# A change to a kernel

A Trainium2 kernel in Tile for eight cores. Each change is traced through the code before it is run; then its result is given, and at the end why.

## The inputs

From the reference program:

~~~python
kernel_name = 'mk_adj_resnorm_d2_adj_r2_974245'
_drawn_inputs = setup_float32
def setup_float32(seed: int=0):
    np.random.seed(seed)
    _w = jnp.asarray
    def _rec_inputs():
        import jax
        import jax.numpy as jnp
        _gk = jax.random.key(0)
        x = -0.0005207 + 1.001 * jax.random.normal(jax.random.fold_in(_gk, 1), (8192, 128), jnp.float32)
        _a = jax.random.bernoulli(jax.random.fold_in(_gk, 2), 0.000244141, (8192, 8192))
        _a = jnp.logical_or(_a, jnp.eye(8192, dtype=bool))
        _af = _a.astype(jnp.float32)
        _af = _af * jax.random.uniform(jax.random.fold_in(_gk, 3), (8192, 8192), jnp.float32, 0.05, 1)
        adj = _af
        return (x, adj)
    x, adj = _rec_inputs()
    def _L0_gnn_setup():
        import jax, jax.numpy as jnp
        import numpy as np
        ALPHA = 0.1
        N, F = (8192, 128)
        key = jax.random.key(0)
        k1, k2, k3 = jax.random.split(key, 3)
        x = jax.random.normal(k1, (N, F), dtype=jnp.float32)
        adj = jax.random.uniform(k2, (N, N), dtype=jnp.float32)
        h = jax.random.normal(k3, (N, F), dtype=jnp.float32)
        return {'x': x, 'adj': adj, 'h': h}
    _L0_gnn_all = _L0_gnn_setup()
    _L0_gnn_in = {k: v for k, v in _L0_gnn_all.items() if k in ('h',)}
    del _L0_gnn_all
    def _L1_gnn_setup():
        import jax, jax.numpy as jnp
        import numpy as np
        N = 6144
        F_IN = 128
        F_OUT = 128
        key = jax.random.key(0)
        k1, k2, k3, k4, k5, k6, k7 = jax.random.split(key, 7)
        stdv = 1.0 / np.sqrt(F_OUT)
        return {'feats': jax.random.normal(k1, (N, F_IN), dtype=jnp.float32), 'node_adj': jax.random.normal(k2, (N, N), dtype=jnp.float32), 'edge_adj': jax.random.normal(k3, (N, N), dtype=jnp.float32), 'node_weight': jax.random.uniform(k4, (2 * F_IN, F_OUT), dtype=jnp.float32, minval=-stdv, maxval=stdv), 'node_bias': jax.random.uniform(k5, (F_OUT,), dtype=jnp.float32, minval=-stdv, maxval=stdv), 'edge_weight': jax.random.uniform(k6, (F_IN, F_OUT), dtype=jnp.float32, minval=-stdv, maxval=stdv), 'edge_bias': jax.random.uniform(k7, (F_OUT,), dtype=jnp.float32, minval=-stdv, maxval=stdv)}
    _L1_gnn_all = _L1_gnn_setup()
    _L1_gnn_in = {k: v for k, v in _L1_gnn_all.items() if k in ('node_weight', 'node_bias', 'edge_weight', 'edge_bias')}
    del _L1_gnn_all
    return {'x': x, 'adj': adj, 'L0_gnn_h': _L0_gnn_in['h'], 'L1_gnn_node_weight': _L1_gnn_in['node_weight'], 'L1_gnn_node_bias': _L1_gnn_in['node_bias'], 'L1_gnn_edge_weight': _L1_gnn_in['edge_weight'], 'L1_gnn_edge_bias': _L1_gnn_in['edge_bias']}
def setup_float32(seed=0):
    import zlib
    import numpy as np
    out = dict(_drawn_inputs(seed))
    spreads = {}
    factors = {}
    for name, (base, spread) in spreads.items():
        noise = np.random.default_rng([zlib.crc32(name.encode()), seed]).standard_normal(out[name].shape)
        drawn = base * np.exp(spread * noise) if base else spread * noise
        out[name] = jnp.asarray(drawn.astype(out[name].dtype))
    for name, factor in factors.items():
        out[name] = (out[name] * factor).astype(out[name].dtype)
    return out
def setup_inputs():
    return {k: jnp.asarray(v).astype(jnp.bfloat16) for k, v in setup_float32(0).items()}
~~~

## The kernel

This version passes the check below.

~~~python
import contextlib
import numpy as np
import concourse.bass as bass
from concourse import mybir
from concourse.masks import make_identity
BF = mybir.dt.bfloat16
F32 = mybir.dt.float32
U32 = mybir.dt.uint32
ALU = mybir.AluOpType
ACT = mybir.ActivationFunctionType
ET = mybir.EngineType
GROUP = [list(range(8))]
IU = [(0, 0, 128), (1, 0, 128), (2, 0, 128), (3, 0, 96), (3, 96, 128)]
JU = [[0], [1], [2], [3], [4, 5], [6, 7]]
def input_shard_spec():
    s = ("core_a", "core_b", "hbm")
    return {"adj": (s, None), "L0_gnn_h": (s, None)}
def kernel(tc, ins, outs):
    nc = tc.nc
    x, adj, h = ins["x"], ins["adj"], ins["L0_gnn_h"]
    wn, bn = ins["L1_gnn_node_weight"], ins["L1_gnn_node_bias"]
    we, be = ins["L1_gnn_edge_weight"], ins["L1_gnn_edge_bias"]
    out = outs[0]
    V, S, T, G = nc.vector, nc.scalar, nc.tensor, nc.gpsimd
    pid = nc.sync.partition_id()
    adj_v = adj.rearrange("(g r k) (q m) -> k g q r m", g=4, r=32, k=8, q=4, m=2048)
    x_v = x.rearrange("(p c k) f -> p c (k f)", c=8, p=128, k=8)
    out_v = out.rearrange("(c p k) f -> p c k f", c=8, p=128, k=8)
    with contextlib.ExitStack() as es:
        const = es.enter_context(tc.sbuf_pool(name="const", bufs=1))
        xgp = es.enter_context(tc.sbuf_pool(name="xg", bufs=1))
        work = es.enter_context(tc.sbuf_pool(name="work", bufs=1))
        zps = es.enter_context(tc.psum_pool(name="zp", bufs=2))
        accs = es.enter_context(tc.psum_pool(name="acc", bufs=1))
        sgA = es.enter_context(tc.sbuf_pool(name="sgA", bufs=4))
        raw_stack = contextlib.ExitStack()
        rawp = raw_stack.enter_context(tc.sbuf_pool(name="raw", bufs=1))
        adjT = [const.tile([128, 8, 4, 256, 2], BF, name=f"adjT{u}") for u in range(4)]
        adjT32 = [t[:].rearrange("p c b i e -> p (c b i e)").bitcast(U32).rearrange(
            "p (cb g r) -> p cb g r", cb=32, g=8) for t in adjT]
        xs = xgp.tile([128, 8, 1024], BF, name="xs", offset=0)
        x1l = const.tile([128, 8, 128], BF, name="x1l")
        x1g = [const.tile([128, 8, len(ks), 128], BF, name=f"x1g{u}") for u, ks in enumerate(JU)]
        lh = const.tile([128, 2, 8, 128], BF, name="lh")
        res = const.tile([128, 8, 128], BF, name="res")
        wp_t = const.tile([128, 128], BF, name="wp")
        wn_t = const.tile([128, 128], BF, name="wn")
        we_t = const.tile([128, 128], BF, name="we")
        bias = const.tile([128, 2, 128], BF, name="bias")
        warm = const.tile([128, 128], BF, name="warm")
        eps1 = const.tile([128, 1], F32, name="eps1")
        eps2 = const.tile([128, 1], F32, name="eps2")
        id32 = const.tile([128, 128], F32, name="id32")
        idb = const.tile([128, 128], BF, name="idb")
        V.memset(warm[:], 0.0)
        S.preload_act_table_set("natural_log_exp_and_others")
        raws = {}
        SLOT = {(k, g): v for k in range(8) for g, v in enumerate({0: (0, 1, 2, 3), 1: (0, 1, 2, 0), 2: (3, 1, 2, 0)}.get(k, (1, 2, 0, 3)))}
        def load(k, g):
            raw = rawp.tile([128, 2048], BF, name="raw", tag=f"raw{SLOT[k, g]}")
            nc.sync.dma_start(out=raw[:], in_=adj_v[k, g])
            raws[k, g] = raw
        def load_lh(a, b):
            nc.sync.dma_start(out=lh[:, 0, a:b], in_=x[bass.ds(pid * 1024, 1024), :].rearrange("(p k) f -> p k f", k=8)[:, a:b])
            nc.sync.dma_start(out=lh[:, 1, a:b], in_=h.rearrange("(p k) f -> p k f", k=8)[:, a:b])
        def load_x(c):
            nc.sync.dma_start(out=xs[:, c], in_=x_v[:, c])
        G.memset(eps1[:], 1e-5 / 0.81)
        G.memset(eps2[:], 1e-5)
        make_identity(nc, id32[:])
        G.tensor_copy(out=idb[:], in_=id32[:])
        def residual(E, a):
            t = work.tile([128, 2, 128], F32, name="rt", tag="u")
            E.tensor_scalar(out=t[:], in0=lh[:, 1, a:a + 2], scalar1=0.1 / 0.9, scalar2=None, op0=ALU.mult)
            E.scalar_tensor_tensor(out=res[:, a:a + 2], in0=lh[:, 0, a:a + 2], scalar=1 / 0.9, in1=t[:], op0=ALU.mult, op1=ALU.add)
        def transposes(k, gs=range(4), parts=1):
            u, ki = k // 2, k % 2
            n = 32 // parts
            for g in gs:
                r32 = raws[k, g][:].bitcast(U32).rearrange("p (r cb) -> p cb r", r=32, cb=32)
                for o in range(0, 32, n):
                    V.transpose(out=adjT32[u][:, o:o + n, ki * 4 + g], in_=r32[:, o:o + n])
        zt = {}
        def ph1(k):
            u, ki = k // 2, k % 2
            zt[k] = zps.tile([128, 128], F32, name="z")
            for t in range(64):
                c, kk = t // 8, t % 8
                T.matmul(zt[k][:], lhsT=adjT[u][:, c, kk // 2, ki * 128:(ki + 1) * 128, kk % 2],
                         rhs=xs[:, c, kk * 128:(kk + 1) * 128], start=(t == 0), stop=False)
            T.matmul(zt[k][:], lhsT=idb[:], rhs=res[:, k], start=False, stop=True)
        def ph1_part(k, r0, r1):
            u, ki = k // 2, k % 2
            if r0 == 0:
                zt[k, "T"] = zps.tile([128, 128], F32, name="z")
            for t in range(64):
                c, kk = t // 8, t % 8
                T.matmul(zt[k, "T"][:, r0:r1], lhsT=xs[:, c, kk * 128:(kk + 1) * 128],
                         rhs=adjT[u][:, c, kk // 2, ki * 128 + r0:ki * 128 + r1, kk % 2],
                         start=(r0 == 0 and t == 0), stop=(r1 == 128 and t == 63), skip_group_check=True)
        def ph1_turn(k):
            zT = work.tile([128, 128], F32, name="zT", tag="x2")
            S.copy(out=zT[:], in_=zt[k, "T"][:])
            zt[k] = zps.tile([128, 128], F32, name="z")
            T.matmul(zt[k][:], lhsT=idb[:], rhs=res[:, k], start=True, stop=False)
            T.matmul(zt[k][:], lhsT=zT[:], rhs=id32[:], start=False, stop=True)
        def small(tag):
            return work.tile([128, 1], F32, name=tag, bufs=2)
        def ln1(k):
            z = zt[k]
            junk = work.tile([128, 128], BF, name="junk")
            sm, nm, sq, lg, rs, nr = (small(t) for t in ("sm", "nm", "sq", "lg", "rs", "nr"))
            S.activation(out=junk[:], in_=z[:], func=ACT.Identity, accum_out=sm[:])
            S.mul(nm[:], sm[:], -1.0 / 128)
            S.activation(out=junk[:], in_=z[:], func=ACT.Square, bias=nm[:], accum_out=sq[:])
            S.activation(out=lg[:], in_=sq[:], func=ACT.Ln, scale=1.0 / 128, bias=eps1[:])
            S.activation(out=rs[:], in_=lg[:], func=ACT.Exp, scale=-0.5)
            S.activation(out=nr[:], in_=nm[:], func=ACT.Copy, scale=rs[:])
            S.activation(out=x1l[:, k], in_=z[:], func=ACT.Identity, scale=rs[:], bias=nr[:])
        def exchange(u):
            ks = JU[u]
            with tc.collective(replica_groups=GROUP, shared_outs=[x1g[u][:]], sems=1) as cc:
                (recv,) = cc.sems
                inc = cc.remote_dma_broadcast_einops(x1g[u][:], x1l[:, ks[0]:ks[0] + len(ks)], remote_sem=recv,
                                                     repeat="R (a b) k f -> S (R a) b k f", sizes={"a": 16, "b": 8})
                cc.wait_inc(recv, inc, acquire=[x1g[u][:]])
        acc = {}
        for i in range(4):
            w = 256 if i < 3 else 192
            a = accs.tile([128, 512], F32, name=f"ps{i}")
            acc[i, "p"], acc[i, "s"] = (a, 0), (a, w)
        a = accs.tile([128, 512], F32, name="e01")
        acc[0, "e"], acc[1, "e"] = (a, 0), (a, 256)
        a = accs.tile([128, 512], F32, name="e2")
        acc[2, "e"] = (a, 0)
        again = {(3, "e"): (acc[0, "e"][0], 0), (4, "p"): (acc[0, "p"][0], 0), (4, "s"): (acc[0, "p"][0], 64),
                 (4, "e"): (acc[2, "p"][0], 0)}
        acc.update(again)
        ed4 = acc[1, "p"][0]
        adjv = [t[:].rearrange("p c b (k i) e -> p c b k i e", k=2) for t in adjT]
        def width(i):
            return 2 * (IU[i][2] - IU[i][1])
        opened = set()
        def warmup(n):
            for _ in range(4 * n):
                T.matmul(acc[3, "p"][0][:, 0:128], lhsT=warm[:], rhs=warm[:], start=True, stop=True)
        def mm(i, nm, off, w, rhs, last):
            a, o = acc[i, nm]
            bank = (id(a), (i, nm) in again)
            st = bank not in opened
            opened.add(bank)
            out_ = a[:, o + off:o + off + rhs.free_size()]
            if len(rhs.shape) == 3:
                out_ = out_.rearrange("p (k i) -> p k i", k=2)
            T.matmul(out_, lhsT=w, rhs=rhs, start=st, stop=last, skip_group_check=True)
        sg = {}
        def signs(pool, i, js, c0, cs, ks):
            u, r0, r1 = IU[i]
            e0, n = js[0] % 2, len(js)
            w = 128 * len(ks) if ks else width(i)
            pt = pool.tile([128, cs, w, n], BF, name="pt")
            st = pool.tile([128, cs, w, n], BF, name="st")
            sg[i, js, c0, ks] = (pt, st)
            if r1 - r0 == 128:
                o = (ks[0] % 2) * 128 if ks else 0
                blk = adjT[u][:, c0:c0 + cs, js[0] // 2, o:o + w, e0:e0 + n]
                pv, sv = pt[:], st[:]
            else:
                blk = adjv[u][:, c0:c0 + cs, js[0] // 2, :, r0:r1].rearrange("p c k i e -> p c k (i e)")
                pv, sv = (t[:].rearrange("p c (k i) e -> p c k (i e)", k=2) for t in (pt, st))
            V.tensor_scalar(out=pv, in0=blk, scalar1=0.0, scalar2=None, op0=ALU.is_gt)
            V.tensor_scalar(out=sv, in0=blk, scalar1=0.0, scalar2=None, op0=ALU.is_lt)
        done_e = set()
        UJ = {k: (u, k - ks[0]) for u, ks in enumerate(JU) for k in ks}
        def x1w(c, kj):
            u, e = UJ[kj]
            return x1g[u][:, c, e]
        def edge(i, c, kj, ks=None):
            u, r0, r1 = IU[i]
            if ks is None:
                off, rhs = 0, adjv[u][:, c, kj // 2, :, r0:r1, kj % 2]
            else:
                off = (ks[0] % 2) * 128
                rhs = adjT[u][:, c, kj // 2, off:off + 128 * len(ks), kj % 2]
            mm(i, "e", off, x1w(c, kj), rhs, kj == 7 and c == 7)
        def edge_blocks(blocks):
            blocks = list(blocks)
            while blocks:
                ki, kj = blocks.pop(0)
                ks = [ki]
                if (ki ^ 1, kj) in blocks:
                    blocks.remove((ki ^ 1, kj))
                    ks = sorted([ki, ki ^ 1])
                for c in range(8):
                    edge(ki // 2, c, kj, ks)
                done_e.update((k, kj) for k in ks)
        def products(i, js, c0, cs, which, rows, only=None):
            for c in range(c0, c0 + cs):
                for e, kj in enumerate(js):
                    if only is not None and kj != only:
                        continue
                    if "e" in which:
                        ks = [k for k in (2 * i, 2 * i + 1) if (k, kj) not in done_e] if i < 3 else None
                        if ks != []:
                            edge(i, c, kj, ks)
                    if "p" in which:
                        pt, st = sg[i, js, c0, rows]
                        o = (rows[0] % 2) * 128 if rows else 0
                        mm(i, "p", o, x1w(c, kj), pt[:, c - c0, :, e], c == 7 and kj == 7)
                        mm(i, "s", o, x1w(c, kj), st[:, c - c0, :, e], c == 7 and kj == 7)
        fin = {}
        def evac_ps(i):
            pb = work.tile([128, width(i)], BF, name=f"pb{i // 4}")
            nb = work.tile([128, width(i)], BF, name=f"nb{i // 4}")
            for t, nm in ((pb, "p"), (nb, "s")):
                a, o = acc[i, nm]
                S.copy(out=t[:], in_=a[:, o:o + width(i)])
            fin[i] = {"p": pb, "n": nb}
        def evac_e(i):
            eb = work.tile([128, width(i)], BF, name=f"eb{i // 4}")
            a, o = acc[i, "e"]
            S.copy(out=eb[:], in_=a[:, o:o + width(i)])
            fin[i]["e"] = eb
        def node_mm(i):
            u_, r0, r1 = IU[i]
            w = r1 - r0
            nd = zps.tile([w, 2, 128], F32, name="z")
            for k in range(2):
                sl = slice(k * w, (k + 1) * w)
                T.matmul(nd[:, k], lhsT=fin[i]["p"][:, sl], rhs=wp_t[:], start=True, stop=False)
                T.matmul(nd[:, k], lhsT=fin[i]["n"][:, sl], rhs=wn_t[:], start=False, stop=True)
            r = work.tile([w, 2, 128], F32, name="r")
            V.tensor_tensor(out=r[:], in0=nd[:], in1=bias[0:w, 0:1].broadcast_to([w, 2, 128]), op=ALU.add)
            V.scalar_tensor_tensor(out=r[:], in0=r[:], scalar=0.0, in1=res[r0:r1, 2 * u_:2 * u_ + 2], op0=ALU.max, op1=ALU.add)
            fin[i]["r"] = r
        def edge_mm(i):
            w = width(i) // 2
            ed = zps.tile([w, 2, 128], F32, name="z")
            for k in range(2):
                T.matmul(ed[:, k], lhsT=fin[i]["e"][:, k * w:(k + 1) * w], rhs=we_t[:], start=True, stop=True)
            fin[i]["ed"] = ed
        def rstd(mv, w, n):
            lg = work.tile([w, n], F32, name="lg2")
            rs = work.tile([w, n], F32, name="rs2")
            S.activation(out=lg[:], in_=mv[:, :, 1], func=ACT.Ln, bias=eps2[0:w])
            S.activation(out=rs[:], in_=lg[:], func=ACT.Exp, scale=-0.5)
            return rs
        def ln2_a(i):
            u_, r0, r1 = IU[i]
            w = r1 - r0
            u = work.tile([w, 2, 128], F32, name="u", tag="u")
            V.tensor_tensor(out=u[:], in0=fin[i]["r"][:], in1=fin[i]["ed"][:], op=ALU.add)
            bst = work.tile([w, 2, 6], F32, name="bst")
            mv = work.tile([w, 2, 2], F32, name="bmv")
            for k in range(2):
                V.bn_stats(out=bst[:, k], in_=u[:, k])
            for k in range(2):
                V.bn_aggr(out=mv[:, k], in_=bst[:, k])
            fin[i]["ln"] = (u, mv, rstd(mv, w, 2))
        def ln2_b(i):
            u, mv, rs = fin[i]["ln"]
            u_, r0, r1 = IU[i]
            x2 = work.tile([r1 - r0, 2, 128], BF, name="x2", tag="x2")
            for k in range(2):
                V.tensor_scalar(out=x2[:, k], in0=u[:, k], scalar1=mv[:, k, 0:1], scalar2=rs[:, k:k + 1],
                                op0=ALU.subtract, op1=ALU.mult)
            gather(i, x2[:], "R p k f -> S p R k f")
        def gather(i, x2, pattern, **kw):
            u_, r0, r1 = IU[i]
            g = gat[r0:r1, :, 2 * u_:2 * u_ + 2]
            with tc.collective(replica_groups=GROUP, shared_outs=[g], sems=1) as cc:
                (recv,) = cc.sems
                inc = cc.remote_dma_broadcast_einops(g, x2, remote_sem=recv, repeat=pattern, **kw)
                cc.wait_inc(recv, inc, acquire=[g])
            nc.sync.dma_start(out=out_v[r0:r1, :, 2 * u_:2 * u_ + 2], in_=g)
        def last_node():
            nd = zps.tile([64, 128], F32, name="z")
            T.matmul(nd[:], lhsT=fin[4]["p"][:], rhs=wp_t[:], start=True, stop=False)
            T.matmul(nd[:], lhsT=fin[4]["n"][:], rhs=wn_t[:], start=False, stop=True)
            r = work.tile([64, 128], F32, name="r", tag="r")
            rb = work.tile([64, 128], BF, name="rb")
            V.tensor_tensor(out=r[:], in0=nd[:], in1=bias[0:64, 0], op=ALU.add)
            V.tensor_scalar(out=rb[:], in0=r[:], scalar1=0.0, scalar2=None, op0=ALU.max)
            fin[4]["r"] = rb
        def last_pre():
            ed = ed4[0:64, 0:128]
            T.matmul(ed, lhsT=idb[0:64, 0:64], rhs=fin[4]["r"][:], start=True, stop=False, skip_group_check=True)
            for k in range(2):
                T.matmul(ed4[32 * k:32 * k + 32, 0:128], lhsT=idb[:, 96:128], rhs=res[:, 6 + k], start=False, stop=False,
                         skip_group_check=True)
        def last():
            evac_e(4)
            ed = ed4[0:64, 0:128]
            T.matmul(ed, lhsT=fin[4]["e"][:], rhs=we_t[:], start=False, stop=True, skip_group_check=True)
            bst = work.tile([64, 6], F32, name="bst4")
            mv = work.tile([64, 1, 2], F32, name="bmv4")
            V.bn_stats(out=bst[:], in_=ed)
            V.bn_aggr(out=mv[:, 0], in_=bst[:])
            rs = rstd(mv, 64, 1)
            x2 = work.tile([64, 128], BF, name="x24", tag="junk")
            V.tensor_scalar(out=x2[:], in0=ed, scalar1=mv[:, 0, 0:1], scalar2=rs[:, 0:1], op0=ALU.subtract, op1=ALU.mult)
            gather(4, x2[:], "R (k p) f -> S p R k f", sizes={"k": 2, "p": 32})
        fill = {0: [(0, 0)], 1: [(1, 0)], 2: [(0, 1), (1, 1), (2, 0), (2, 1)],
                3: [(3, 0), (3, 1), (0, 2), (1, 2), (2, 2), (3, 2)],
                4: [(4, 0), (4, 1), (0, 3), (1, 3), (2, 3), (3, 3)],
                5: [(5, 0), (5, 1), (4, 2), (5, 2), (4, 3), (5, 3)],
                6: [(0, 4), (1, 4), (0, 5), (1, 5)], 7: [(2, 4), (3, 4), (2, 5), (3, 5)]}
        E0, E1 = (0, (0,), 0, 8, (0,)), (0, (1,), 0, 8, (0,))
        E2 = [(0, (0, 1), c0, 4, (1,)) for c0 in (0, 4)]
        E3, E4 = ([(1, (0, 1), c0, 4, (k,)) for c0 in (0, 4)] for k in (2, 3))
        def early_signs(*es):
            for i, js, c0, cs, rows in es:
                signs(sgA, i, js, c0, cs, rows)
        def early(*es, only=None):
            for i, js, c0, cs, rows in es:
                products(i, js, c0, cs, "ps", rows, only)
        steps = []
        steps += [(i, (0, 1), c0, 8, "e", None) for i in (0, 1) for c0 in (0,)]
        for i, w in ((0, "pse"), (1, "pse"), (2, "pse"), (3, "pse"), (4, "ps"), (4, "e")):
            for js in ((0, 1), (2, 3), (4, 5), (6, 7))[i < 2:]:
                cs = 8 if i == 4 else 2
                steps += [(i, js, c0, cs, w, None) for c0 in range(0, 8, cs)]
        need = [s for s in steps if "p" in s[4]]
        st = dict(done=0, signed=0, cur=0)
        pos_of = {s[:3] + s[5:]: n_ for n_, s in enumerate(need)}
        todo = []
        def sign_to(n, pools):
            while st["signed"] < min(n, len(need)):
                signs(pools[st["signed"] % len(pools)], *need[st["signed"]][:4], need[st["signed"]][5])
                st["signed"] += 1
        def run_step(ahead):
            s = steps[st["done"]]
            i, js, c0, cs, w, rows = s
            if "p" in w:
                st["cur"] = pos_of[s[:3] + s[5:]] + 1
            sign_to(st["cur"] + ahead, (sgA, sgB))
            for t in [t for t in todo if t[0] <= st["done"]]:
                todo.remove(t)
                t[1]()
            products(*s)
            st["done"] += 1
            d = st["done"]
            if js[-1] == 7 and c0 + cs == 8:
                if w == "pse":
                    tasks = (0, evac_ps), (0, evac_e), (2, node_mm), (3, edge_mm), (5, ln2_a), (6, ln2_b)
                    if i == 3:
                        tasks = (0, evac_ps), (0, evac_e), (1, node_mm), (2, edge_mm), (3, ln2_a), (3, ln2_b)
                elif w == "ps":
                    tasks = (0, evac_ps), (2, lambda i: last_node()), (4, lambda i: last_pre())
                else:
                    tasks = ()
                for dt, f in tasks:
                    todo.append((d + dt, lambda f=f, i=i: f(i)))
        with tc.manual_schedule(engines={ET.PE, ET.DVE, ET.Activation, ET.Pool, ET.SP}):
            load_x(0)
            for g in range(4):
                load(0, g)
            for c in range(1, 8):
                if c == 6:
                    load_lh(0, 2)
                load_x(c)
            for k in range(1, 8):
                for g in range(4):
                    load(k, g)
                    if (k, g) == (2, 3):
                        load_lh(2, 4)
                    if (k, g) == (3, 3):
                        load_lh(4, 8)
                if k == 5:
                    nc.sync.dma_start(out=wp_t[:], in_=wn[0:128, :])
                    nc.sync.dma_start(out=wn_t[:], in_=wn[128:256, :])
                    nc.sync.dma_start(out=we_t[:], in_=we[:, :])
                    for n_, v in enumerate((bn, be)):
                        nc.sync.dma_start(out=bias[:, n_], in_=v.rearrange("(o f) -> o f", o=1).broadcast_to([128, 128]))
            warmup(24)
            def after(k):
                ln1(k)
                for u, ks in enumerate(JU):
                    if ks[-1] == k:
                        exchange(u)
            transposes(0)
            early_signs(E0)
            residual(V, 0)
            ph1(0)
            after(0)
            warmup(6)
            transposes(1, parts=2)
            early_signs(*E2)
            ph1_part(1, 0, 32)
            ph1_part(1, 32, 64)
            edge_blocks([(0, 0)])
            early(E0)
            ph1_part(1, 64, 128)
            edge_blocks([(1, 0)])
            ph1_turn(1)
            after(1)
            early(*E2, only=0)
            transposes(2, (0, 1), parts=2)
            transposes(2, (2, 3), parts=2)
            residual(V, 2)
            ph1_part(2, 0, 64)
            ph1_part(2, 64, 128)
            edge_blocks([(2, 0)])
            ph1_turn(2)
            after(2)
            early_signs(E1)
            edge_blocks([(0, 1), (1, 1), (2, 1)])
            early(E1)
            early(*E2, only=1)
            transposes(3, (0, 1))
            early_signs(E3[0])
            transposes(3, (2,))
            early_signs(E3[1])
            transposes(3, (3,))
            early(*E3)
            for k in range(3, 8):
                if k > 3:
                    transposes(k)
                if k in (4, 6):
                    residual(V, k)
                if k == 6:
                    early_signs(*E4)
                ph1(k)
                after(k)
                edge_blocks(fill.get(k, ()))
                if k == 6:
                    early(*E4)
            for k in range(8):
                G.tensor_tensor(out=res[:, k], in0=x1l[:, k], in1=bias[:, 1], op=ALU.add)
            gat = xgp.tile([128, 8, 8, 128], BF, name="gat", offset=0)
            raw_stack.close()
            sgB = es.enter_context(tc.sbuf_pool(name="sgB", bufs=4, reuse_waits="tile"))
            while st["done"] < len(steps):
                run_step(5)
            for t in todo:
                t[1]()
            last()
~~~

## The check

Each version is built for the chip and then run in the instruction-level simulator with its race detector on. The run must end, and the outputs must be finite and agree with the reference within bounds. A version can fail by a data race, a semaphore race, a deadlock, NaN or inf, wrong values, a read of memory that it has not written, or a refusal by the build. The simulator fills memory that was never written with NaN and refuses most reads of bytes that still belong to an earlier tile. Tile gives a tile its slot at its first write; tiles of one tag take their slots in the order in which the code first writes them, while other ready work may be reordered; a deadlock over slots is found when the kernel is built.

## Change 1, to the kernel above

~~~diff
--- before.py
+++ after.py
@@ -10,7 +10,9 @@
 ACT = mybir.ActivationFunctionType
 ET = mybir.EngineType
 GROUP = [list(range(8))]
-IU = [(0, 0, 128), (1, 0, 128), (2, 0, 128), (3, 0, 96), (3, 96, 128)]
+LP = 24
+LW = 2 * LP
+IU = [(0, 0, 128), (1, 0, 128), (2, 0, 128), (3, 0, 128 - LP), (3, 128 - LP, 128)]
 JU = [[0], [1], [2], [3], [4, 5], [6, 7]]
 def input_shard_spec():
     s = ("core_a", "core_b", "hbm")
@@ -48,6 +50,7 @@
         we_t = const.tile([128, 128], BF, name="we")
         bias = const.tile([128, 2, 128], BF, name="bias")
         warm = const.tile([128, 128], BF, name="warm")
+        sel = const.tile([128, 2, LW], BF, name="sel")
         eps1 = const.tile([128, 1], F32, name="eps1")
         eps2 = const.tile([128, 1], F32, name="eps2")
         id32 = const.tile([128, 128], F32, name="id32")
@@ -65,10 +68,13 @@
             nc.sync.dma_start(out=lh[:, 1, a:b], in_=h.rearrange("(p k) f -> p k f", k=8)[:, a:b])
         def load_x(c):
             nc.sync.dma_start(out=xs[:, c], in_=x_v[:, c])
+        G.memset(sel[:], 0.0)
         G.memset(eps1[:], 1e-5 / 0.81)
         G.memset(eps2[:], 1e-5)
         make_identity(nc, id32[:])
         G.tensor_copy(out=idb[:], in_=id32[:])
+        for k in range(2):
+            G.tensor_copy(out=sel[:, k, k * LP:(k + 1) * LP], in_=id32[:, 128 - LP:128])
         def residual(E, a):
             t = work.tile([128, 2, 128], F32, name="rt", tag="u")
             E.tensor_scalar(out=t[:], in0=lh[:, 1, a:a + 2], scalar1=0.1 / 0.9, scalar2=None, op0=ALU.mult)
@@ -124,22 +130,22 @@
                 inc = cc.remote_dma_broadcast_einops(x1g[u][:], x1l[:, ks[0]:ks[0] + len(ks)], remote_sem=recv,
                                                      repeat="R (a b) k f -> S (R a) b k f", sizes={"a": 16, "b": 8})
                 cc.wait_inc(recv, inc, acquire=[x1g[u][:]])
+        def width(i):
+            return 2 * (IU[i][2] - IU[i][1])
         acc = {}
         for i in range(4):
-            w = 256 if i < 3 else 192
+            w = width(i)
             a = accs.tile([128, 512], F32, name=f"ps{i}")
             acc[i, "p"], acc[i, "s"] = (a, 0), (a, w)
         a = accs.tile([128, 512], F32, name="e01")
         acc[0, "e"], acc[1, "e"] = (a, 0), (a, 256)
         a = accs.tile([128, 512], F32, name="e2")
         acc[2, "e"] = (a, 0)
-        again = {(3, "e"): (acc[0, "e"][0], 0), (4, "p"): (acc[0, "p"][0], 0), (4, "s"): (acc[0, "p"][0], 64),
+        again = {(3, "e"): (acc[0, "e"][0], 0), (4, "p"): (acc[0, "p"][0], 0), (4, "s"): (acc[0, "p"][0], LW),
                  (4, "e"): (acc[2, "p"][0], 0)}
         acc.update(again)
         ed4 = acc[1, "p"][0]
         adjv = [t[:].rearrange("p c b (k i) e -> p c b k i e", k=2) for t in adjT]
-        def width(i):
-            return 2 * (IU[i][2] - IU[i][1])
         opened = set()
         def warmup(n):
             for _ in range(4 * n):
@@ -274,32 +280,31 @@
                 cc.wait_inc(recv, inc, acquire=[g])
             nc.sync.dma_start(out=out_v[r0:r1, :, 2 * u_:2 * u_ + 2], in_=g)
         def last_node():
-            nd = zps.tile([64, 128], F32, name="z")
+            for k in range(2):
+                T.matmul(ed4[0:LW, 0:128], lhsT=sel[:, k], rhs=res[:, 6 + k], start=(k == 0), stop=False, skip_group_check=True)
+            nd = zps.tile([LW, 128], F32, name="z")
             T.matmul(nd[:], lhsT=fin[4]["p"][:], rhs=wp_t[:], start=True, stop=False)
             T.matmul(nd[:], lhsT=fin[4]["n"][:], rhs=wn_t[:], start=False, stop=True)
-            r = work.tile([64, 128], F32, name="r", tag="r")
-            rb = work.tile([64, 128], BF, name="rb")
-            V.tensor_tensor(out=r[:], in0=nd[:], in1=bias[0:64, 0], op=ALU.add)
+            r = work.tile([LW, 128], F32, name="r", tag="r")
+            rb = work.tile([LW, 128], BF, name="rb")
+            V.tensor_tensor(out=r[:], in0=nd[:], in1=bias[0:LW, 0], op=ALU.add)
             V.tensor_scalar(out=rb[:], in0=r[:], scalar1=0.0, scalar2=None, op0=ALU.max)
             fin[4]["r"] = rb
         def last_pre():
-            ed = ed4[0:64, 0:128]
-            T.matmul(ed, lhsT=idb[0:64, 0:64], rhs=fin[4]["r"][:], start=True, stop=False, skip_group_check=True)
-            for k in range(2):
-                T.matmul(ed4[32 * k:32 * k + 32, 0:128], lhsT=idb[:, 96:128], rhs=res[:, 6 + k], start=False, stop=False,
-                         skip_group_check=True)
+            ed = ed4[0:LW, 0:128]
+            T.matmul(ed, lhsT=idb[0:LW, 0:LW], rhs=fin[4]["r"][:], start=False, stop=False, skip_group_check=True)
         def last():
             evac_e(4)
-            ed = ed4[0:64, 0:128]
+            ed = ed4[0:LW, 0:128]
             T.matmul(ed, lhsT=fin[4]["e"][:], rhs=we_t[:], start=False, stop=True, skip_group_check=True)
-            bst = work.tile([64, 6], F32, name="bst4")
-            mv = work.tile([64, 1, 2], F32, name="bmv4")
+            bst = work.tile([LW, 6], F32, name="bst4")
+            mv = work.tile([LW, 1, 2], F32, name="bmv4")
             V.bn_stats(out=bst[:], in_=ed)
             V.bn_aggr(out=mv[:, 0], in_=bst[:])
-            rs = rstd(mv, 64, 1)
-            x2 = work.tile([64, 128], BF, name="x24", tag="junk")
+            rs = rstd(mv, LW, 1)
+            x2 = work.tile([LW, 128], BF, name="x24", tag="junk")
             V.tensor_scalar(out=x2[:], in0=ed, scalar1=mv[:, 0, 0:1], scalar2=rs[:, 0:1], op0=ALU.subtract, op1=ALU.mult)
-            gather(4, x2[:], "R (k p) f -> S p R k f", sizes={"k": 2, "p": 32})
+            gather(4, x2[:], "R (k p) f -> S p R k f", sizes={"k": 2, "p": LP})
         fill = {0: [(0, 0)], 1: [(1, 0)], 2: [(0, 1), (1, 1), (2, 0), (2, 1)],
                 3: [(3, 0), (3, 1), (0, 2), (1, 2), (2, 2), (3, 2)],
                 4: [(4, 0), (4, 1), (0, 3), (1, 3), (2, 3), (3, 3)],
@@ -346,7 +351,7 @@
                     if i == 3:
                         tasks = (0, evac_ps), (0, evac_e), (1, node_mm), (2, edge_mm), (3, ln2_a), (3, ln2_b)
                 elif w == "ps":
-                    tasks = (0, evac_ps), (2, lambda i: last_node()), (4, lambda i: last_pre())
+                    tasks = (0, evac_ps), (1, lambda i: last_node()), (3, lambda i: last_pre())
                 else:
                     tasks = ()
                 for dt, f in tasks:
~~~

### Trace

1. The diff, in order.
- `LP = 24`, `LW = 48`; `IU` becomes (3, 0, 104) and (3, 104, 128), so unit 3 has width 208 and unit 4 width 48.
- `sel`, a const tile [128, 2, 48] BF, 192 bytes per partition.
- Pool: `G.memset(sel[:], 0.0)`, then two `G.tensor_copy` from `id32[:, 104:128]`.
- `width` moves above `acc`; the offset of (3,"s") becomes 208 and of (4,"s") 48.
- `last_node`: two `sel` matmuls open `ed4` (bank ps1); tiles `nd`, `r`, `rb` shrink to 48 partitions.
- `last_pre`: only the `rb` matmul, with `start=False`.
- `last`: 48 rows, and a gather with p = 24.
- Task delays of unit 4 go from 2 and 4 to 1 and 3.

2. `sel`, who writes it first? `G.memset` zeroes all 96 columns, `make_identity(nc, id32[:])` follows, then the copies. Copy k fills `sel[:, k, k * LP:(k + 1) * LP]`: k=0 columns 0..23, k=1 columns 24..47. GpSimd's cores are not synchronised between Pool instructions, but each copy stays within its own partitions, and Tile orders the id32 dependence. SBUF to SBUF with an F32 to BF conversion is the same form as the `idb` copy. Its only reader is PE, much later. No unwritten byte.

3. Do the `sel` matmuls select the right rows? The result is `lhsT.T @ rhs`. With lhsT `sel[:, k]` [128, 48], row m = 24k + j takes `res[104 + j, 6 + k]`; all other rows get 0. Row 0 gets res[104, 6], row 23 res[127, 6], row 24 res[104, 7], row 47 res[127, 7]. Unit 4 covers rows 104..127 of k = 6, 7, and `fin[4]` columns are in (k i) order, so columns 0..23 are k=0. The rows match. The dropped code needed an output at partition `32 * k`, where 24 would not be a legal column tile; the new output begins at partition 0.

4. Accumulation bits in ps1. Matmul k=0 has `start=(k == 0)`: it clears the bank on quadrants 0 and 1 and writes [0:48, 0:128]. Matmul k=1 adds over the same area, `last_pre` adds `rb`, and `last` adds `we_t` with stop. Does anything else open ps1 in between? Only unit 1 used it, evacuated by `evac_ps(1)` many steps before; unit 4 uses ps0 and ps2, and (3,"e") uses e01. Partitions 48..63 get set bits but are never read. The sum is residual + bias_e + relu(node) + edge, as before.

5. The residual source: `res[:, k]` is rewritten by Pool as x1l + bias before the step loop, and every k is included. `last_node` reads res[:, 6] and res[:, 7] over all 128 partitions; zero weights times finite values stay 0. NaN cannot enter through unwritten rows, since all are written.

6. Unit 3 and 4 shapes. ps3: p 0..207, s 208..415, at most 512 columns. (3,"e") takes 0..207 of e01 after `evac_e(0)` and `evac_e(1)`. (4,"p") takes 0..47 of ps0, (4,"s") 48..95, (4,"e") 0..47 of ps2. `opened` keyed with `again` gives start only on the first matmul of the reused bank; (4,"s") finds clear bits and overwrites. Sign tiles: unit 3 2·208·2 = 832 elements, unit 4 8·48·2 = 768, both under the 1024 that sets the slot. `edge` with 3-D rhs [128, 2, 104] has free size 208, rearranged as k=2: consistent.

7. Partition starts on compute engines. `node_mm(3)` reads `res[0:104, 6:8]` and `bias[0:104]`, both at 0. Unit 4 takes no engine operand at 104: `bias[0:LW, 0]`, `idb[0:LW, 0:LW]`, `eps2[0:48]` start at 0. Only DMAs touch `gat[104:128]` and `out_v[104:128]`. Column slices k·104 of `pb0` are bf16 aligned. Legal.

8. New timing, by hand. Let unit 4's "ps" steps end at done = d; unit 3 ended at d−4, so `node_mm(3)` runs at d−3, `edge_mm(3)` at d−2, `ln2_a(3)` and `ln2_b(3)` at d−1. Then `evac_ps(4)` runs at d, `last_node` at d+1, `last_pre` at d+3, just before the last "e" step. Tag "r" has one buffer: its earlier reader is `ln2_a(3)`, issued at d−1, before the new `r`. Tag "z" has two slots: nd(3) was read at d−3 and ed(3) at d−1, both before nd(4). So no slot cycle. All signs are issued by then, so V reaches `rb` without waiting on later PE work. `last()` follows the loop with todo empty; `last_pre` is already done.

9. The race of `evac_ps(4)` reading ps0 with PE: PE then writes ps2, z and ps1, different banks, and `last_node` depends on `pb1`/`nb1` through Tile. `evac_e(4)` reads ps2 after the last edge matmul. Closed by tracked dependencies.

10. Space, in bytes per partition, padded to 32. Const: adjT 131072, x1l 2048, x1g 16384, lh 4096, res 2048, three weights 768, bias 512, warm 256, eps 64, id32 512, idb 256, sel 192: 158208. xg 16384. Work: u 1024, x2 512, junk 256, smalls 384, pb0/nb0/eb0 1536, pb1/nb1/eb1 288, r 1024, rb 256, lg2/rs2 64, bst 64, bmv 32, bst4 and bmv4 64: 5504. sgA 16384, raw 16384, with sgB later in raw's place. Total 212864, against 208 KiB = 212992: 128 left. The old total is 212768 (minus 192 for sel, plus 96 for the three unit-4 tiles). It fits by this sum; any builder reserve outside it is not printed.

11. PSUM: zp 2 + four ps + e01 + e2 = 8 banks, unchanged.

12. The gathers. Unit 3 sends 104 partitions into `gat[0:104]`; unit 4 sends 48 rows as (k p) = 2·24 into `gat[104:128, :, 6:8]`. The two destinations are disjoint and together cover 128. `inc` comes from the call and is what `wait_inc` uses, so no constant goes stale. How the helper splits 24 or 104 partitions over engines is left out; the Trainium skill's DMA page picks k dividing the dims (8 for 104), with no demand for a multiple of 16 on a plain copy.

13. Weighing. No race, uninitialised read or slot cycle follows from the printed lines. The riskiest new access is the early opening of `ed4` by `sel`; it closes with `start=(k == 0)` covering exactly the 48 rows later added to, and ps1's only earlier user being evacuated. Residual risks are the 128-byte space margin and the gather helper at 24 partitions, both ending in a build refusal if at all. The forecast is a pass.

Verdict before the run: it passes the check (chance of passing: 79 in 100).

### Result

The version was refused by the build.

~~~text
ValueError: Not enough space for pool "raw" with 16 kb per partition, max_allocated=0 in MemoryType.SB. There was 15.96875 kb per partition left
Pool allocated at kernel.py:51
~~~

## Trying a fix

The build refuses pool "raw": its four [128, 2048] BF slots need 16 KB, 16384 bytes per partition, and 15.96875 KB, 16352 bytes, were left. The shortage is 32 bytes. Step 10's tile sizes give 158208 + 16384 + 5504 + 16384 = 196480 before "raw", hence 16512 left out of 212992. The message shows 160 fewer, likely a reserve outside the printed tiles. The change adds `sel`, 192 bytes, and frees 96 in `pb1`, `nb1`, `eb1`; without that net 96, 16448 would be left. `sel` sets it off. A repair must free at least 32 bytes held throughout. `rb` keeps a 256-byte slot for one late use, while "junk" has the same size and is idle between `ln1(7)` and `x24`. Sharing it keeps `sel` and leaves a margin.

~~~diff
--- before.py
+++ after.py
@@ -287,5 +287,5 @@
             T.matmul(nd[:], lhsT=fin[4]["n"][:], rhs=wn_t[:], start=False, stop=True)
             r = work.tile([LW, 128], F32, name="r", tag="r")
-            rb = work.tile([LW, 128], BF, name="rb")
+            rb = work.tile([LW, 128], BF, name="rb", tag="junk")
             V.tensor_tensor(out=r[:], in0=nd[:], in1=bias[0:LW, 0], op=ALU.add)
             V.tensor_scalar(out=rb[:], in0=r[:], scalar1=0.0, scalar2=None, op0=ALU.max)
~~~

Dropping the separate 256-byte slot leaves 16608 bytes for "raw", 224 more than needed; "sgB" later takes the same 16384. The new risk is slot order: `rb` waits for `ln1(7)`, long finished, and `x24` waits for the `last_pre` matmul, which precedes `last()` on PE, so no cycle arises. Gathers with 104 and 24 partitions have not been run and remain the main uncertainty. A pass is the likelier outcome. Chance of passing: 84 in 100.

The patched version passed the check.

The run confirms the cause and that `rb` can share "junk" without a slot deadlock or race; it also clears the gathers with 104 and 24 partitions. It does not itemise the 160 bytes, so a reserve outside the printed tiles stays only likely for them; the patched version was not run on a chip. The patch cures the fault for the check, adds one slot wait, and gives up only the separate slot of `rb`. Overlapping the two slices of `sel` in 72 columns would take 144 bytes, padded to 160, and free exactly the missing 32, with nothing to spare; that was not run.

## Why change 1 failed

Pools that are open together share one SBUF budget, and the build refuses a pool whose slots exceed what is left; the rule comes from the message, which names the pool and the line that allocated it. Adding the net 96 back to the 16352 bytes of the message gives 16448, so before the change 64 bytes were left after "raw". A net growth of 96 overruns that by 32.

On a chip. The build refuses this version, so no program exists and nothing reaches a chip.

The trace in hindsight. Step 10 added the tiles correctly to 212864, but set them against 208 KiB = 212992 and concluded "It fits by this sum". It treated an approximate capacity as an exact limit, though the Trainium skill's SBUF page calls about 208 KiB usable, and it named a possible builder reserve without weighing it. Its own sums showed the risk before the run: the passing total of 212768 leaves at most 224 bytes, and the change spends 96 of them. Step 13 kept the margin as a residual risk but forecast a pass.

Step 12 is also wrong in a detail: by the largest-divisor rule, a dimension of 104 allows 13 engines, not 8. Nothing rests on it. The patched version passed, so its acceptance of the 24-partition gather and of the early opening of `ed4` held.

To carry over. When a change adds a tile or a tag to a kernel already within a few hundred bytes of SBUF capacity, sum all pools in padded bytes and treat "≈208 KiB" as an upper bound, since the builder may offer slightly less. Net growth that takes a large share of that margin is a real risk of refusal, even where the sum still fits.
